# A change to a kernel

A Trainium2 kernel in raw Bass. Each change is traced through the code before it is run; then its result is given, and at the end why.

## The inputs

From the reference program:

~~~python
kernel_name = 'mk_vit_tower_d2_tok_img768_r4_a18938'
~~~

The reference program's inputs, by name, type and shape:

~~~text
x: float32 [64, 96, 96, 3]
L0_tok_gamma: float32 [3840]
L0_tok_beta: float32 [3840]
L0_tok_W: float32 [3840, 192]
L0_tok_b: float32 [192]
L0_attn_W_qkv: float32 [12, 16, 48]
L0_attn_b_qkv: float32 [12, 48]
L0_attn_W_out: float32 [192, 192]
L0_attn_b_out: float32 [192]
L0_ffn_qkv_w: float32 [192, 2304]
L0_ffn_qkv_b: float32 [2304]
L0_ffn_q_norm_w: float32 [64]
L0_ffn_q_norm_b: float32 [64]
L0_ffn_k_norm_w: float32 [64]
L0_ffn_k_norm_b: float32 [64]
L0_ffn_wg_w: float32 [192, 10]
L0_ffn_wg0_w: float32 [192, 2]
L0_ffn_wg1_w: float32 [192, 2]
L0_ffn_proj_w: float32 [768, 192]
L0_ffn_proj_b: float32 [192]
L1_attn_w_qkv: float32 [2304, 192]
L1_attn_w_out: float32 [192, 768]
L1_attn_b_out: float32 [192]
L1_attn_scale: float32 [12]
L1_ffn_w1: float32 [12, 192]
L1_ffn_w2: float32 [3072, 12]
L1_ffn_w_mfc: float32 [3072, 192]
L1_ffn_w_proj: float32 [192, 3072]
~~~

## The kernel

This version passes the check below. Parts that the changes do not touch are left out, as marked.

~~~python
from contextlib import ExitStack
import numpy as np
import concourse.bass as bass
from concourse import mybir
F32 = mybir.dt.float32
F32R = mybir.dt.float32r
BF16 = mybir.dt.bfloat16
F16 = mybir.dt.float16
U32 = mybir.dt.uint32
ALU = mybir.AluOpType
ACT = mybir.ActivationFunctionType
AX = mybir.AxisListType
IMAGES, SIDE, CHANNELS, PATCH = 64, 96, 3, 16
DIM, HEADS = 192, 12
PER_SIDE = SIDE // PATCH
TOKENS = PER_SIDE * PER_SIDE
GROUP_IMAGES = 3
GT = GROUP_IMAGES * TOKENS
GROUPS = 22
# ... lines 20 to 23 left out
WT = 8
# ... lines 25 to 35 left out
def build_in(nc, ins, out, ctx):
    def sem(name):
        return ctx.enter_context(nc.semaphore(name))
    base = (nc.sbuf_base + 63) // 64 * 64
    top = nc.sbuf_usable_end // 64 * 64
    class Plan:
        def __init__(self, at):
            self.at = (at + 31) // 32 * 32
        def __call__(self, name, shape, dtype=F32):
            size = int(np.prod(shape[1:])) * (2 if dtype in (BF16, F16) else 4)
            t = nc.alloc_sbuf_tensor_at(name, shape, dtype, offset=self.at)
            self.at = (self.at + size + 31) // 32 * 32
            assert self.at <= top, (name, self.at, top)
            return t
    fixed = Plan(base)
    h = fixed("h", [GT, GROUPS, DIM])
    ident = fixed("ident", [128, 128])
    ones = fixed("ones", [128, 128])
# ... lines 54 to 60 stand in the diff
    qk_affine = fixed("qk_affine", [128, 4])
    small_at = fixed.at
    wB = fixed("wB", [128, 3, 3, 128])
    oB = fixed("oB", [128, 3, DIM])
    oC = fixed("oC", [128, 6, DIM])
    oD_at = fixed.at
    oD = fixed("oD", [128, 6, DIM])
    out_bias = fixed("out_bias", [GT, 2, DIM])
    region = fixed.at
    QC = 2304 + GATES
    QD = 2304
    weights_at = (top - (4 * 4 * (QC + QD) + 64 * 10)) // 64 * 64
    wreg = Plan(weights_at)
    splitC = [wreg("wC_hi", [128, QC], F32R), wreg("wC_lo", [128, QC], F32R),
              wreg("wC_hi2", [128, QC], F32R), wreg("wC_lo2", [97, QC], F32R)]
# ... lines 76 to 79 left out
    bank = [ctx.enter_context(nc.psum_tensor(f"bank{i}", [128, 512], F32)) for i in range(8)]
    loaded = {n: sem("ld_" + n) for n in ("const", "small", "rawC", "rawD", "ffn", "rawU", "lastU", "wdn", "tokc", "tokw0",
# ... lines 82 to 93 left out
    B = Attention("B", shared, weights=wB, wout={"B": oB}, bias=None, image_of=image_of, row_of=row_of, loaded=loaded, **common)
    F = FeedForward(nc, sem, Plan(region), Plan(shared.end), Plan(small_at), oD_at, bank, h, ident, ones, loaded,
                    Plan(wD_at))
    CD = Attention("CD", shared, weights={"C": splitC, "D": splitD}, wout={"C": oC, "D": oD},
                   bias={"C": out_bias[:, 0, :], "D": out_bias[:, 1, :]}, qk_affine=qk_affine, head_scale=head_scale,
# ... lines 99 to 102 left out
    def _(sp):
        def constants():
            for dst, name in ((ident, "ident"), (owner_f, "owner"), (other_f, "other"), (image_of, "image_of"),
                              (row_of, "row_of")):
                sp.dma_start(dst[:, :], ins[name]).then_inc(loaded["const"], 16)
            sp.dma_start(wB[:, :, :, :], ins["wB"]).then_inc(loaded["small"], 16)
            for dst, name in ((oB[:, :, :], "oB"), (oC[:, :, :], "oC"), (oD[:, :, :], "oD"),
                              (out_bias[:, :, :], "out_bias"), (head_scale[:, :], "head_scale"),
                              (qk_affine[:, :], "qk_affine")):
                sp.dma_start(dst, ins[name]).then_inc(loaded["small"], 16)
# ... lines 113 to 115 left out
        sp.wait_ge(CD.s["O"], GROUPS)
# ... lines 117 to 125 left out
        both = CD.tensor(pe)
# ... lines 127 to 137 left out
    def _(act):
        act.preload_act_table_set("natural_log_exp_and_others")
        both = CD.scalar(act)
        first = B.scalar(act, both, beside=prep.scalar)
        pA.scalar(act, first)
        act.wait_ge(loaded["small"], 112)
# ... lines 144 to 152 left out
        both = CD.vector(dve)
# ... lines 154 to 172 left out
def phase_tokenizer(nc, ctx, sem, early, plan, bank, h, ones, loaded):
    class A:
        pass
    p = A()
# ... lines 177 to 186 left out
    bias = plan("A_bias", [GT, DIM])
    st = [plan(f"A_st{s}", [GT, 5]) for s in range(4)]
    s_w, s_rows, s_rows_sb, s_bias, s_sq, s_sum = (sem("A_" + n) for n in (
        "w", "rows", "rows_sb", "bias", "sq", "sum"))
# ... lines 191 to 214 left out
    def vector(dve, ahead):
        dve.wait_ge(loaded["tokc"], 64)
        for k in range(SHIFTS):
            weights_here(dve, k)
            for t in range(WT):
                scale = gb[:, k * WT + t, 0:1]
                if k == 0:
                    dve.tensor_scalar(w[:, t, 0:DIM], w5[:, 0, t, :], scale, None, ALU.mult).then_inc(s_w, 1)
                else:
                    dve.wait_ge(s_w, (k - 1) * WT + t + 1)
                    dve.scalar_tensor_tensor(out=w[:, t, 0:DIM], in0=w5[:, k, t, :], scalar=scale,
                                             in1=w[:, t, 0:DIM], op0=ALU.mult, op1=ALU.add).then_inc(s_w, 1)
        dve.tensor_copy(w[:, :, DIM:], seen[:, 1:2].unsqueeze(1).to_broadcast([WROWS, WT, 1])).then_inc(s_w, 1)
# ... lines 228 to 231 left out
        dve.scalar_tensor_tensor(out=w[:, :, 0:DIM], in0=wbank[0:WROWS, 0:DIM].unsqueeze(1).to_broadcast([WROWS, WT, DIM]),
                                 scalar=seen[:, 1:2], in1=w[:, :, 0:DIM], op0=ALU.mult, op1=ALU.add).then_inc(s_w, 1)
        dve.tensor_copy(bias[:, :], wbank[0:GT, 256:256 + DIM]).then_inc(s_bias, 1)
# ... lines 235 to 246 left out
        def finish(n):
            dve.wait_ge(s_rstd, n + 1)
            dve.scalar_tensor_tensor(out=h[:, n, :], in0=obank[n % 4][0:GT, 0:DIM], scalar=st[n % 4][:, 4:5],
                                     in1=bias[:, :], op0=ALU.mult, op1=ALU.add).then_inc(s_h, 1)
# ... lines 251 to 261 left out
    def scalar(act, ahead):
# ... lines 263 to 270 left out
        def root(n):
            t = st[n % 4]
            act.wait_ge(s_var, n + 1)
            act.activation(t[:, 3:4], t[:, 2:3], ACT.Ln, bias=1e-3, scale=-1.0).then_inc(s_log, 1)
            act.wait_ge(s_log, n + 1)
            act.activation(t[:, 4:5], t[:, 3:4], ACT.Exp, scale=-0.5).then_inc(s_rstd, 1)
# ... lines 277 to 319 left out
def weight_prep(nc, sem, plan, loaded, splitC, splitD):
# ... lines 321 to 323 left out
    QC = splitC[0].shape[1]
    QD = splitD[0].shape[1]
# ... lines 326 to 342 left out
    def vector(dve, g):
# ... lines 344 to 351 left out
        else:
            dve.wait_ge(s_mean, n + 1)
            m = mean[lo:hi, n, :].unsqueeze(2).to_broadcast([hi - lo, 24, 64])
# ... lines 355 to 402 left out
def after(eng, s, count):
    if count > 0:
        eng.wait_ge(s, count)
def attention_buffers(plan, limit, end):
# ... lines 407 to 416 left out
    b.xh = [plan(f"t_xh{s}", [128, 2, GT], F32R) for s in two]
    b.xl = [plan(f"t_xl{s}", [128, GT], F32R) for s in two]
    b.xe = [plan(f"t_xe{s}", [97, GT], F32R) for s in two]
    b.v = [plan(f"t_v{s}", [GT, 768 + GATES]) for s in range(4)]
    b.ss = [plan(f"t_ss{s}", [GT, 128]) for s in two]
    b.lg = [plan(f"t_lg{s}", [GT, 128]) for s in two]
    b.rn = [plan(f"t_rn{s}", [GT, 128]) for s in two]
    b.kS = [plan(f"t_kS{s}", [128, HEADS, GT]) for s in two]
# ... lines 425 to 441 left out
    b.sq = plan("t_sq", [GT, 1536])
# ... lines 443 to 445 left out
class Attention:
    gate_parts = 13
    gate_ops = 19
    def __init__(self, kind, buf, weights, wout, bias, nc, sem, bank, h, ident, ones, owner, other,
                 qk_affine=None, head_scale=None, image_of=None, row_of=None, tail=None, loaded=None,
# ... lines 451 to 454 left out
        self.kind, self.b, self.w, self.wout, self.bias = kind, buf, weights, wout, bias
# ... lines 456 to 460 left out
        small = kind == "B"
        self.n = GROUPS if small else 2 * GROUPS
        self.third = self.n - GROUPS
        self.image_of, self.row_of = image_of, row_of
        self.rows = 32 if small else 64
        self.per_tile = 128 // self.rows
        self.tiles = HEADS // self.per_tile
        self.qk_uses = 2 if small else 4
        self.qk_act = 2 if small else 4
        self.x_turns = self.n + 7 if tail else self.n
        self.turns = [("x", g, 0) for g in range(3)] + [("qk", 0, u) for u in range(self.qk_uses)]
        for g in range(self.n + 1) if small else ():
            before, more = g > 0, g + 1 < self.n
            self.turns += [("qk", g + 1, 0)] if more else []
            self.turns += [("p", g - 1, 0)] if before else []
            self.turns += [("x", g + 3, 0)] if g + 3 < self.n else []
            self.turns += [("p", g - 1, 1)] if before else []
            self.turns += [("qk", g + 1, 1)] if more else []
            self.turns += [("p", g - 1, 2)] if before else []
        for g in range(self.n + 1) if not small else ():
            before, more = g > 0, g + 1 < self.n
            self.turns += [("x", g + 3, 0)] if g + 3 < self.x_turns else []
            self.turns += [("p", g - 1, 0), ("p", g - 1, 1)] if before else []
            self.turns += [("qk", g + 1, 0)] if more else []
            self.turns += [("p", g - 1, 2)] if before else []
            self.turns += [("qk", g + 1, u) for u in range(1, self.qk_uses)] if more else []
        self.turns += [("x", n, 0) for n in range(self.n + 4, self.x_turns)]
        self.vd = 32 if small else 64
# ... lines 489 to 496 stand in the diff
        self.s_parts = 3 if small else 2
        self.max_parts = 3 if small else 4
    def at(self, g):
        return self.kind if self.kind == "B" else "C" if g < GROUPS else "D"
    def nth_of(self, g, second, third, k):
        return min(g, GROUPS) * second + max(g - GROUPS, 0) * third + k + 1 if g >= 0 else 0
    def split(self, g):
        return self.nth_of(g, 2, 1, 1 if self.at(g) == "C" else 0)
    def turned(self, what, g, n=0):
        return self.turns.index((what, g, n)) + 1 if g >= 0 else 0
    def by_vector(self, turn):
        kind = self.at(turn[1])
        return turn[0] == "qk" and (kind == "D" and turn[2] >= 2 or kind == "B" and turn[2] == 0)
    def banks_of(self, turn):
        if self.past and turn[0] == "x" and turn[1] < 3:
            return self.qbank
        return self.qkbank if self.qkbank and turn[0] == "qk" else self.tbank
    def place(self, at):
        banks = self.banks_of(self.turns[at])
        return sum(self.banks_of(t) is banks for t in self.turns[:at])
    def evacuated(self, eng, what, g, n=0, last_user=False, and_earlier=False):
        if g < 0:
            return
        at = self.turns.index((what, g, n))
        if last_user:
            banks = self.banks_of(self.turns[at])
            same = [i for i in range(at) if self.banks_of(self.turns[i]) is banks]
            if len(same) < len(banks):
                return
            at = same[-len(banks)]
        late = sum(self.by_vector(t) for t in self.turns[:at + 1])
        by_vector = self.by_vector(self.turns[at])
        if and_earlier or not by_vector:
            after(eng, self.s["Tev"], at + 1 - late)
        if late and (and_earlier or by_vector):
            after(eng, self.s["kev"], late)
    def turn_bank(self, what, g, n=0):
        at = self.turns.index((what, g, n))
        banks = self.banks_of(self.turns[at])
        return banks[self.place(at) % len(banks)]
    def scored(self, g):
        return nth(g, self.s_parts, self.s_parts - 1)
# ... lines 539 to 546 left out
    def vector(self, dve, ahead=None, beside=None):
# ... lines 548 to 559 left out
        def norm_apply(g):
# ... lines 561 to 563 left out
            self.evacuated(dve, "x", g - 2)
            if past and g < 2:
                after(dve, past.s["T"], past.turned("x", GROUPS - 2 + g))
# ... lines 567 to 573 left out
        def split_hi(g):
            k = g % 2
            self.evacuated(dve, "x", g)
            after(dve, s["Q"], nth(g - 2, self.q_per, self.q_per - 1))
            dve.tensor_copy(b.xh[k][:, :, :], b.xt[(g + self.base) % 3][:, 0:2, :]).then_inc(s["xh"], 1)
            if self.at(g) == "C":
                dve.tensor_copy(b.xe[k][0:LO, :], b.xt[(g + self.base) % 3][0:LO, 1, :]).then_inc(s["xh"], 1)
        def squares_sum(g, m):
            k = g % 2
            after(dve, s["sq"], nth(g, 2, m))
            v = b.sq[:, 768 * m:768 * m + 768]
            if self.at(g) == "C":
                dve.tensor_reduce(b.ss[k][:, 12 * m:12 * m + 12], v.rearrange("p (a d) -> p a d", d=64),
                                  AX.X, ALU.add).then_inc(s["ss"], 1)
            else:
                dve.tensor_reduce(b.ss[k][:, 64 * m:64 * m + 64], v.rearrange("p (d a) -> p d a", a=HEADS),
                                  AX.X, ALU.add).then_inc(s["ss"], 1)
        def normalise(g, m):
            k = g % 2
            v = b.raw[k][:, 768 * m:768 * m + 768].rearrange("p (a d) -> p a d", d=64)
            if self.at(g) == "C":
                after(dve, s["norm"], self.nth_of(g, 4, 8, 2 * m + 1))
                r = b.rn[k][:, 12 * m:12 * m + 12].unsqueeze(2).to_broadcast([GT, 12, 64])
            else:
                after(dve, s["norm"], self.nth_of(g, 4, 8, 4 * m + 3))
                r = b.rn[k][:, 64 * m:64 * m + 64].unsqueeze(1).to_broadcast([GT, 12, 64])
            dve.tensor_tensor(v, v, r, ALU.mult).then_inc(s["qn"], 1)
        def row_max(g, c):
            after(dve, s["S"], nth(g, self.s_parts, c if kind == "B" else c // 2))
# ... lines 603 to 607 left out
        def weigh(g, c):
# ... lines 609 to 613 left out
            if self.at(g) == "C":
                if c == 0:
                    after(dve, s["gate_d"], nth(g, self.gate_ops, self.gate_ops - 1))
                dve.tensor_tensor(b.rinv[:, sl], b.rinv[:, sl], b.gate[k][:, sl], ALU.mult)\
                   .then_inc(s["rg"], 1)
                after(dve, s["rg"], nth(g, 3, c))
            p = b.p[k][:, sl, :]
            dve.tensor_tensor(p, p, b.rinv[:, sl].unsqueeze(2).to_broadcast([GT, 4, GT]),
                              ALU.mult).then_inc(s["pn"], 1)
        def scale_q(g, u):
            after(dve, s["T"], self.turned("qk", g, u))
            if u == 2:
                after(dve, s["S"], self.scored(g - 2))
            t0 = 3 * (u - 2)
            src = self.turn_bank("qk", g, u)[:, 0:3 * GT].rearrange("p (a n) -> p a n", a=3)
            dve.tensor_tensor(b.qT[g % 2][:, t0:t0 + 3, :], src,
                              self.head_scale[:, 6 + t0:9 + t0].unsqueeze(2).to_broadcast([128, 3, GT]),
                              ALU.mult).then_inc(s["kev"], 1)
# ... lines 632 to 638 left out
        def tail_apply(f):
            if self.tail and 0 <= f < GROUPS:
                t, k, n = self.tail, f % 2, f + self.third + 7
                after(dve, t.s["rstd"], f + 1)
                after(dve, s["T"], self.turned("x", n - 2))
                for to, c in ((slice(256, 448), slice(0, DIM)), (slice(448, 512), slice(128, DIM))):
                    dve.tensor_scalar(b.xf[n % 2][:, to], self.h[:, f, c], t.mv[k][:, 0:1], t.rstd[k][:, 0:1],
                                      ALU.subtract, ALU.mult).then_inc(t.s["xf"], 1)
        def tail_split(f):
            if self.tail and 0 <= f < GROUPS:
                t, n = self.tail, f + self.third + 7
                x = b.xt[(n + self.base) % 3][:, 2:4, :]
                self.evacuated(dve, "x", n)
                dve.tensor_copy(t.xh[:, :, t.cols(f)], x).then_inc(t.s["xh"], 1)
                dve.tensor_reduce(t.pooled[:, :, 3 * f:3 * f + 3], x.rearrange("p a (m n) -> p a m n", n=TOKENS),
                                  AX.X, ALU.add).then_inc(t.s["pool"], 1)
        def spread_k(g):
# ... lines 656 to 665 stand in the diff
            if kind != "B":
                after(dve, s["hb"], nth(g, 1, 0))
            x = self.h[:, g % GROUPS, :]
            dve.tensor_tensor(x, self.pv[1][0:GT, 256:256 + DIM], x, ALU.add).then_inc(s["h"], 1)
        def values_in(g):
            after(dve, s["Q"], nth(g, 1, 0))
            after(dve, s["PV"], nth(g - 4, 1, 0))
            dve.tensor_copy(b.v[(g + self.base) % 4][:, 0:384], self.qbank[0][0:GT, 0:384])\
               .then_inc(s["Qev"], 1)
        def gates(g, part):
            k = g % 2
            gv, gs, g10 = b.g[k], b.gs[k], b.g10[k]
            logits = b.v[(g + self.base) % 4][:, 768:768 + GATES]
            pair = lambda t: t.rearrange("p (a c) -> p a c", c=2)
            first = (0, 4, 6, 7, 9, 10, 11, 12, 13, 14, 15, 16, 17)[part]
            if part:
                after(dve, s["gate_d"], nth(g, self.gate_ops, first - 1))
            if part == 0:
                after(dve, s["Qev"], nth(g, self.q_per, 5))
                dve.tensor_reduce(gs[:, 0:1], logits[:, 0:10], AX.X, ALU.max).then_inc(s["gate_d"], 1)
                dve.tensor_reduce(gs[:, 1:3], pair(logits[:, 10:14]), AX.X, ALU.max).then_inc(s["gate_d"], 1)
                after(dve, s["gate_d"], nth(g, self.gate_ops, 1))
                dve.tensor_scalar(gv[:, 0:10], logits[:, 0:10], gs[:, 0:1], None, ALU.subtract)\
                   .then_inc(s["gate_d"], 1)
                dve.tensor_tensor(pair(gv[:, 10:14]), pair(logits[:, 10:14]),
                                  gs[:, 1:3].unsqueeze(2).to_broadcast([GT, 2, 2]), ALU.subtract)\
                   .then_inc(s["gate_d"], 1)
            elif part == 1:
                after(dve, s["gate_a"], nth(g, 1, 0))
                dve.tensor_reduce(gs[:, 0:1], gv[:, 0:10], AX.X, ALU.add).then_inc(s["gate_d"], 1)
                dve.tensor_reduce(gs[:, 1:3], pair(gv[:, 10:14]), AX.X, ALU.add).then_inc(s["gate_d"], 1)
            elif part == 2:
                dve.reciprocal(gs[:, 3:6], gs[:, 0:3]).then_inc(s["gate_d"], 1)
            elif part == 3:
                dve.tensor_scalar(g10[:, 0:10], gv[:, 0:10], gs[:, 3:4], None, ALU.mult).then_inc(s["gate_d"], 1)
                dve.tensor_tensor(pair(gv[:, 10:14]), pair(gv[:, 10:14]),
                                  gs[:, 4:6].unsqueeze(2).to_broadcast([GT, 2, 2]), ALU.mult)\
                   .then_inc(s["gate_d"], 1)
            elif part == 4:
                dve.max(b.top[k][:, :], g10[:, :]).then_inc(s["gate_d"], 1)
            elif part == 5:
                dve.tensor_copy(b.pick[k][:, 0:2], b.top[k][:, 0:2]).then_inc(s["gate_d"], 1)
            elif part == 6:
                dve.match_replace(out=b.gone[k][:, :], in_to_replace=b.pick[k][:, :], in_values=g10[:, :],
                                  imm_value=-2.0).then_inc(s["gate_d"], 1)
            elif part == 7:
                dve.scalar_tensor_tensor(out=gv[:, 0:10], in0=b.gone[k][:, 0:10], scalar=-2.0, in1=g10[:, 0:10],
                                         op0=ALU.is_equal, op1=ALU.mult).then_inc(s["gate_d"], 1)
            elif part == 8:
                dve.tensor_reduce(gs[:, 6:7], gv[:, 0:10], AX.X, ALU.add).then_inc(s["gate_d"], 1)
            elif part == 9:
                dve.tensor_scalar(gs[:, 7:8], gs[:, 6:7], float(np.finfo(np.float32).eps), None, ALU.max)\
                   .then_inc(s["gate_d"], 1)
            elif part == 10:
                dve.reciprocal(gs[:, 8:9], gs[:, 7:8]).then_inc(s["gate_d"], 1)
            elif part == 11:
                dve.tensor_scalar(gs[:, 9:10], gs[:, 8:9], gv[:, 11:12], 4.0, ALU.mult, ALU.mult)\
                   .then_inc(s["gate_d"], 1)
            else:
                dve.tensor_scalar(b.gate[k][:, 2:12], gv[:, 0:10], gs[:, 9:10], None, ALU.mult)\
                   .then_inc(s["gate_d"], 1)
                dve.tensor_scalar(b.gate[k][:, 0:2], gv[:, 12:14], gv[:, 10:11], 4.0, ALU.mult, ALU.mult)\
                   .then_inc(s["gate_d"], 1)
        def begin():
            for k in range(2):
                dve.memset(b.xf[k][:, 0:384], 0.0).then_inc(s["init"], 1)
            yield
            for n in range(4):
                if n >= 2:
                    dve.wait_ge(s["init"], 2)
# ... lines 736 to 739 left out
            dve.wait_ge(self.loaded["small"], 112)
            for k in range(2):
                spare = b.xf[k][:, 0:384].rearrange("p (t c) -> p t c", c=128)
                dve.memset(spare[:, :, 64:65], 1.0).then_inc(s["init"], 1)
                dve.tensor_copy(spare[:, :, 65:68],
                                self.image_of[:, :].unsqueeze(1).to_broadcast([GT, 3, GROUP_IMAGES]))\
                   .then_inc(s["init"], 1)
            dve.tensor_scalar(self.w[:, :, 0, :], self.w[:, :, 0, :], float(DIM) ** -0.5, None, ALU.mult)\
               .then_inc(s["init"], 1)
# ... lines 749 to 756 left out
        def begin_beside():
            for k in range(2):
                dve.memset(b.xe[k][64:97, :].bitcast(F32), 0.0).then_inc(s["init"], 1)
                dve.memset(b.g10[k][:, :], -1.0).then_inc(s["init"], 1)
                dve.memset(b.pick[k][:, :], -1.0).then_inc(s["init"], 1)
            dve.wait_ge(s["init"], 6)
            for k in range(2):
                dve.memset(b.xe[k][64:65, :].bitcast(F32), 1.0).then_inc(s["init"], 1)
                dve.memset(b.xe[k][96:97, :].bitcast(F32), 1.0).then_inc(s["init"], 1)
            dve.tensor_scalar(self.qk_affine[:, 0:2], self.qk_affine[:, 0:2], 0.125, None, ALU.mult)\
               .then_inc(s["init"], 1)
            dve.reciprocal(self.head_scale[:, 6:12], self.head_scale[:, 0:6]).then_inc(s["init"], 1)
# ... lines 769 to 889 left out
    def gpsimd(self, pool):
        s, b = self.s, self.b
        self.prep.finished(pool, 5, 6)
        def squares(g, m):
            k = g % 2
            after(pool, s["Qev"], nth(g, self.q_per, 2 * m + 1))
            after(pool, s["ss"], nth(g - 1, 2, m))
            after(pool, s["xl"], nth(min(g + 1, self.n - 1), 2, 1))
            v = b.raw[k][:, 768 * m:768 * m + 768]
            sq = b.sq[:, 768 * m:768 * m + 768]
            if self.at(g) == "D":
                v = v.rearrange("p (a d) -> p a d", d=64)
                sq = sq.rearrange("p (d a) -> p a d", a=HEADS)
            pool.tensor_tensor(sq, v, v, ALU.mult).then_inc(s["sq"], 1)
        def split_lo(g):
            k = g % 2
            after(pool, s["xh"], self.nth_of(g, 2, 1, 0))
            after(pool, s["xl"], nth(g - 1, 2, 1))
            after(pool, s["sq"], nth(g - 2, 2, 1))
            pool.tensor_tensor(b.xl[k][:, :], b.xt[(g + self.base) % 3][:, 0, :], b.xh[k][:, 0, :].bitcast(F32), ALU.subtract)\
                .then_inc(s["xl"], 1)
            after(pool, s["xl"], nth(g, 2, 0))
            pool.tensor_tensor(b.xh[k][LO:128, 1, :], b.xt[(g + self.base) % 3][LO:128, 1, :], b.xh[k][LO:128, 1, :].bitcast(F32),
                               ALU.subtract).then_inc(s["xl"], 1)
        def add_bias(g):
            after(pool, s["xf"], nth(g, 1, 0))
            h = self.h[:, g % GROUPS, :]
            pool.tensor_tensor(h, h, self.bias[self.at(g)], ALU.add).then_inc(s["hb"], 1)
        def tail_lo(f):
            if self.tail and 0 <= f < GROUPS:
                t, x, c = self.tail, b.xt[(f + self.third + 7 + self.base) % 3], self.tail.cols(f)
                after(pool, t.s["xh"], f + 1)
                after(pool, t.s["xl"], 2 * f)
                pool.tensor_tensor(t.xl[:, c], x[:, 2, :], t.xh[:, 0, c].bitcast(F32), ALU.subtract)\
                    .then_inc(t.s["xl"], 1)
                after(pool, t.s["xl"], 2 * f + 1)
                pool.tensor_tensor(t.xh[LO:128, 1, c], x[LO:128, 3, :], t.xh[LO:128, 1, c].bitcast(F32),
                                   ALU.subtract).then_inc(t.s["xl"], 1)
        def second(g):
            after(pool, s["xf"], nth(g, 1, 0))
            after(pool, s["T"], self.turned("x", g - 2))
            x = b.xf[g % 2]
            pool.tensor_copy(x[:, DIM:256], x[:, 128:DIM]).then_inc(s["xd"], 1)
# ... lines 933 to 936 left out
        after(pool, s["xl"], nth(1, 2, 1))
        second(2)
        for g in range(-2, self.n + 1):
            if self.tail:
                after(pool, self.tail.s["xl"], 2 * (g - self.third - 4))
# ... lines 942 to 950 left out
            if g == self.n - 3:
                after(pool, s["Q"], nth(self.n - 1, self.q_per, self.q_per - 1))
                after(pool, self.tail.s["xl"], 2 * (g - self.third - 3))
# ... lines 954 to 956 left out
            if g == self.n - 2:
                after(pool, self.tail.s["xl"], 2 * (g - self.third - 3))
# ... lines 959 to 962 left out
    def scalar(self, act, ahead=None, beside=None):
        s, b, kind, past = self.s, self.b, self.kind, self.past
        def norm_root(g):
            k = g % 2
            after(act, s["mv"], nth(g, 1, 0))
            act.activation(b.logv[k][:, :], b.mv[k][:, 1:2], ACT.Ln, bias=1e-5).then_inc(s["log"], 1)
            after(act, s["log"], nth(g, 1, 0))
            act.activation(b.rstd[k][:, :], b.logv[k][:, :], ACT.Exp, scale=-0.5).then_inc(s["rstd"], 1)
        def copy_x(g):
            after(act, s["T"], self.turned("x", g))
            t = self.turn_bank("x", g)
# ... lines 974 to 976 left out
            elif kind != "B":
                after(act, s["xl"], nth(g - 3, 2, 1))
                after(act, s["xh"], self.split(g - 3))
            f = g - self.third - 7
            if self.tail and f >= 0:
                hi = 4
                after(act, self.tail.s["xl"], 2 * (f - 2))
                after(act, self.tail.s["xh"], f - 2)
# ... lines 985 to 987 left out
        def tail_root(f):
            if self.tail and 0 <= f < GROUPS:
                t, k = self.tail, f % 2
                after(act, t.s["mv"], f + 1)
                act.activation(t.logv[k][:, :], t.mv[k][:, 1:2], ACT.Ln, bias=1e-5).then_inc(t.s["log"], 1)
                after(act, t.s["log"], f + 1)
                act.activation(t.rstd[k][:, :], t.logv[k][:, :], ACT.Exp, scale=-0.5).then_inc(t.s["rstd"], 1)
        def copy_chunk(g, c):
            k = g % 2
            after(act, s["Q"], nth(g, self.q_per, c))
            src = self.qbank[c % 2]
            if c < 4:
                if c == 0:
                    after(act, s["T"], self.turned("qk", g - 2, self.qk_uses - 1))
                    if g == 0:
                        self.prep.finished(act, 5, 6)
                act.copy(b.raw[k][:, 384 * c:384 * c + 384], src[0:GT, 0:384]).then_inc(s["Qev"], 1)
            else:
                if c == 4:
# ... lines 1007 to 1009 left out
                    if self.at(g - 4) == "C":
                        after(act, s["gate_d"], nth(g - 4, self.gate_ops, self.gate_ops - 1))
                w = 384 + (GATES if self.at(g) == "C" and c == 5 else 0)
                act.copy(b.v[(g + self.base) % 4][:, 384 * (c - 4):384 * (c - 4) + w], src[0:GT, 0:w]).then_inc(s["Qev"], 1)
        def roots(g, m):
            k = g % 2
            if self.at(g) == "C":
                after(act, s["ss"], nth(g, 2, m))
                sl = slice(12 * m, 12 * m + 12)
                act.activation(b.lg[k][:, sl], b.ss[k][:, sl], ACT.Ln, bias=1e-5, scale=1.0 / 64).then_inc(s["norm"], 1)
                after(act, s["norm"], self.nth_of(g, 4, 8, 2 * m))
                act.activation(b.rn[k][:, sl], b.lg[k][:, sl], ACT.Exp, scale=-0.5).then_inc(s["norm"], 1)
            else:
                after(act, s["ss"], nth(g, 2, m))
                sl = slice(64 * m, 64 * m + 64)
                act.activation(b.lg[k][:, sl], b.ss[k][:, sl], ACT.Ln, bias=1e-19).then_inc(s["norm"], 1)
                after(act, s["norm"], self.nth_of(g, 4, 8, 4 * m))
                act.activation(b.rn[k][:, sl], b.lg[k][:, sl], ACT.Exp, scale=0.5).then_inc(s["norm"], 1)
                after(act, s["norm"], self.nth_of(g, 4, 8, 4 * m + 1))
# ... lines 1029 to 1034 stand in the diff
                after(act, s["S"], self.scored(g - 2))
            src = self.turn_bank("qk", g, u)[:, 0:3 * GT].rearrange("p (a n) -> p a n", a=3)
            to, t0, n = (b.kS, 3 * u, 0) if u < self.qk_uses // 2 else (b.qT, 3 * (u - self.qk_uses // 2), 2)
            to = to[g % 2][:, t0:t0 + 3, :]
            if self.at(g) == "C":
                act.activation(to, src, ACT.Identity, scale=self.qk_affine[:, n:n + 1],
                               bias=self.qk_affine[:, n + 1:n + 2]).then_inc(s["Tev"], 1)
            else:
                act.copy(to, src).then_inc(s["Tev"], 1)
        def exps(g, c):
            after(act, s["max"], nth(g, self.max_parts, c if c < 2 else self.max_parts - 1))
            if c == 0:
                after(act, s["T"], self.turned("p", g - 2, 2))
            for n in range(4):
                m = 4 * c + n
                act.activation(b.p[g % 2][:, m, :], self.scores_of(g, m), ACT.Exp,
                               bias=b.nmax[:, m:m + 1], accum_out=b.rsum[:, m:m + 1]).then_inc(s["exp"], 1)
        def copy_p(g, c):
            after(act, s["T"], self.turned("p", g, c))
            if c == 0:
                after(act, s["PV"], nth(g - 1, len(self.pv_split), len(self.pv_split) - 1))
            src = self.turn_bank("p", g, c)[0:GT, 0:4 * GT]
            act.copy(b.pT[:, 4 * c:4 * c + 4, :], src.rearrange("p (a n) -> p a n", a=4)).then_inc(s["Tev"], 1)
        def copy_o(g, n):
            w, t0 = self.pv_split[n], 4 * n
            after(act, s["PV"], nth(g, len(self.pv_split), n))
            if n == 0:
                after(act, s["O"], nth(g - 1, 1, 0))
            act.copy(b.oT[:, t0:t0 + w, :], self.pv[n][:, 0:w * GT].rearrange("p (a n) -> p a n", a=w))\
               .then_inc(s["PVev"], 1)
        def gate_exp(g):
            k = g % 2
            after(act, s["gate_d"], nth(g, self.gate_ops, 3))
            act.activation(b.g[k][:, 0:GATES], b.g[k][:, 0:GATES], ACT.Exp).then_inc(s["gate_a"], 1)
        def begin():
            for n in range(4):
                norm_root(n)
                yield
            act.wait_ge(s["init"], self.inits)
            for n in range(2):
                copy_x(n)
                yield
            for n in range(2):
                if n == 0:
# ... lines 1079 to 1084 stand in the diff
            act.wait_ge(s["init"], self.inits)
            norm_root(0)
            norm_root(1)
            yield
            copy_x(0)
            norm_root(2)
            norm_root(3)
            yield
            copy_x(1)
            yield
            copy_chunk(0, 0)
            copy_chunk(0, 1)
            yield
            copy_chunk(0, 2)
            copy_chunk(0, 3)
# ... lines 1100 to 1113 left out
            gate_exp(0)
            copy_chunk(1, 4)
            copy_chunk(1, 5)
            yield
            for u in range(4):
                copy_qk(0, u)
            roots(1, 0)
            norm_root(5)
            yield
        for _ in begin() if kind == "B" else begin_beside():
            yield
        def next_begins(g, place):
            if (g, place) in ((18, 1), (20, 0), (20, 2), (21, 0), (21, 1), (21, 2), (22, 0), (22, 1), (22, 2)):
                next(ahead)
        for g in range(GROUPS + 2) if kind == "B" else ():
            this, before = g < GROUPS, 0 < g <= GROUPS
            if this:
                exps(g, 0)
            if g >= 2:
                copy_o(g - 2, 0)
            if before:
                copy_p(g - 1, 0)
# ... lines 1136 to 1141 stand in the diff
                copy_p(g - 1, 1)
            if g + 1 < GROUPS:
                copy_qk(g + 1, 1)
            if g and g + 5 < GROUPS:
                norm_root(g + 5)
            next_begins(g, 1)
            if this:
                exps(g, 2)
            if before:
                copy_p(g - 1, 2)
            beside(act, g)
            next_begins(g, 2)
        if kind == "B":
            return
        def keep_tile(g, place):
            if self.tail and (g - self.n, place) in self.tail.KEEP_PLACES:
                after(act, s["ss"], nth(self.n - 1, 2, 1))
# ... lines 1159 to 1223 left out
    def tensor(self, pe, ahead=None):
        s, b, kind, past = self.s, self.b, self.kind, self.past
        I = self.ident
        def turn_x(g):
            k = g % 2
            t = self.turn_bank("x", g)
# ... lines 1230 to 1232 left out
            else:
                after(pe, s["xf"], nth(g, 1, 0))
                if kind != "B":
                    after(pe, s["xd"], nth(g, 1, 0))
# ... lines 1237 to 1240 left out
            self.evacuated(pe, "x", g, last_user=True)
            if past and g == 0:
                after(pe, past.s["Qev"], GROUPS)
            if past and g == 1:
                past.evacuated(pe, "qk", GROUPS - 1, 1)
# ... lines 1246 to 1249 left out
            mm.then_inc(s["T"], 1)
        def project(g, c):
# ... lines 1252 to 1254 left out
            if kind == "B":
                self.evacuated(pe, "x", g)
# ... lines 1257 to 1261 left out
            if g == 0 and c < 2:
                self.evacuated(pe, "x", c)
            if g == 1 and c == 0:
                self.evacuated(pe, "x", 2)
            if c == 0:
                if g == 0:
                    self.prep.finished(pe, 3, 4)
                if g == GROUPS:
                    self.prep.finished(pe, 5, 6)
                after(pe, s["xh"], self.split(g))
                after(pe, s["xl"], nth(g, 2, 1))
            n = 384 + (GATES if self.at(g) == "C" and c == 5 else 0)
            cols = slice(384 * c, 384 * c + n)
            o = dst[0:GT, 0:n]
            hi, lo, hi2, lo2 = self.w[self.at(g)]
            last = b.xe[k][0:97, :] if self.at(g) == "C" else b.xh[k][:, 1, :]
            pe.matmul(o, b.xh[k][:, 0, :], hi[:, cols], start=True, stop=False)
            pe.matmul(o, b.xh[k][:, 0, :], lo[:, cols], start=False, stop=False)
            pe.matmul(o, b.xl[k][:, :], hi[:, cols], start=False, stop=False)
            pe.matmul(o, b.xh[k][:, 1, :], hi2[:, cols], start=False, stop=False)
            pe.matmul(o, last, lo2[:, cols], start=False, stop=True).then_inc(s["Q"], 1)
        def turn_qk(g, u):
            k = g % 2
# ... lines 1285 to 1290 stand in the diff
            for n in range(3):
                o = bank[:, n * GT:(n + 1) * GT]
                if kind == "B":
                    mm = pe.matmul(o, self.w[:, n, u, :], b.xt[(g + self.base) % 3][:, n, :], start=True, stop=True)
                else:
                    mm = pe.transpose(o, b.raw[k][:, 128 * (3 * u + n):128 * (3 * u + n + 1)], I[0:GT, 0:GT])
            mm.then_inc(s["T"], 1)
# ... lines 1298 to 1303 stand in the diff
                return
            if g == 0 and c == 0:
                pe.wait_ge(self.masked, 2)
            after(pe, s["exp"], 12 * g + 8 * c)
            tiles, heads = (4 * c, 4) if c == 0 else (4, 2)
            for t in self.sbank:
                pe.matmul(t[0:GT, 0:heads * GT], self.owner[:, :], self.other[:, 0:heads * GT], start=True, stop=True,
                          skip_group_check=True)
            for n in range(heads):
                for j in range(2):
                    lo, hi = self.head_rows(j)
                    mm = pe.matmul(self.sbank[j][0:GT, n * GT:(n + 1) * GT], b.qT[g % 2][lo:hi, tiles + n, :],
                                   b.kS[g % 2][lo:hi, tiles + n, :], start=False, stop=True, skip_group_check=True)
            mm.then_inc(s["S"], 1)
        def turn_p(g, c):
            t = self.turn_bank("p", g, c)
            self.evacuated(pe, "p", g, c, last_user=True)
# ... lines 1321 to 1323 left out
            mm.then_inc(s["T"], 1)
        def values(g, n):
# ... lines 1326 to 1330 left out
            self.evacuated(pe, "p", g, 1 if per == 2 and n == 0 else 2)
# ... lines 1332 to 1339 left out
        def output(g):
# ... lines 1341 to 1345 left out
            mm.then_inc(s["O"], 1)
        if kind == "B":
            pe.wait_ge(self.loaded["const"], 80)
            pe.wait_ge(self.loaded["small"], 112)
        after(pe, s["init"], self.inits)
# ... lines 1351 to 1451 left out
class FeedForward:
    NT = GROUPS * GT
    NI = GROUPS * GROUP_IMAGES
    BITS = 30
# ... lines 1456 to 1465 left out
    def __init__(self, nc, sem, plan, late, small, small_end, bank, h, ident, ones, loaded, weights):
        self.h, self.ident, self.bank, self.loaded = h, ident, bank, loaded
        two = range(2)
        late_at, first_raw_at, above = late.at, small.at, weights.at
        self.xh = late("f_xh", [128, 2, self.NT], F32R)
        self.xl = late("f_xl", [128, self.NT], F32R)
# ... lines 1472 to 1479 left out
        self.small = late("f_small", [128, 24])
# ... lines 1481 to 1483 left out
        self.both = late("f_both", [128, 128], F16)
# ... lines 1485 to 1490 left out
        self.raw = [raw_of(small, 0), raw_of(over, 1)]
        assert small.at <= small_end and over.at <= above, (small.at, small_end, over.at, above)
# ... lines 1493 to 1513 left out
        self.slots = [slot(plan, n) for n in range(3)] + [slot(small, 3)]
        assert small.at <= small_end
        self.oT = [small(f"f_oT{n}", [128, unit]) for n in two]
        below = Plan_at(small, first_raw_at)
# ... lines 1518 to 1529 left out
        names = ("stats mv log rstd xf xh xl pool layers c1s max pre exp cand count step "
                 "base eq across total padding mT mTev early relu up hid hi lo dn high low h oT back").split()
# ... lines 1532 to 1582 left out
    def early_up(self, pe, j):
# ... lines 1584 to 1586 left out
        if j < self.BESIDE:
            pe.wait_ge(s["xl"], 2 * (g0 + n))
# ... lines 1589 to 1616 left out
    def tensor_select(self, pe):
        s, sm = self.s, self.small
# ... lines 1619 to 1668 left out
    def scalar_select(self, act):
        s, sm = self.s, self.small
        act.wait_ge(s["layers"], 1)
        act.activation(self.c1[:, 0:IMAGES], self.bank[6][0:12, 0:IMAGES], ACT.Relu, scale=1.0 / TOKENS)\
# ... lines 1673 to 1676 left out
        for c in range(self.half // 512):
            act.activation(self.p[:, 512 * c:512 * c + 512], self.bank[c][:, :], ACT.Exp, bias=sm[:, 7:8],
# ... lines 1679 to 1688 left out
        for q in range(3):
            act.wait_ge(s["mT"], q + 1)
            for a in range(2):
                src = self.bank[q][:, :].rearrange("p (t a n) -> p t a n", a=2, n=IMAGES)
                act.copy(into[:, 4 * q:4 * q + 4, a, 0:IMAGES], src[:, :, a, :]).then_inc(s["mTev"], 1)
# ... lines 1694 to 1704 left out
    def vector_select(self, dve):
        s, sm, w = self.s, self.small, self.word
# ... lines 1707 to 1777 left out
    def project_up(self, pe, bank, g0, n, t):
# ... lines 1779 to 1782 left out
        pe.matmul(o, hi[:, f], self.xh[:, 0, cols], start=True, stop=False)
        pe.matmul(o, lo[:, f], self.xh[:, 0, cols], start=False, stop=False)
        pe.matmul(o, hi[:, f], self.xl[:, cols], start=False, stop=False)
        pe.matmul(o, hi2[:, f], self.xh[:, 1, cols], start=False, stop=False)
        return pe.matmul(o, lo2[:, f], self.xh[:, 1, cols], start=False, stop=True)
# ... lines 1788 to 1798 left out
        m, bank, past = self.live(i)
# ... lines 1800 to 1805 left out
    def tensor_mlp(self, pe):
        s = self.s
        order = self.order
        def down(m):
# ... lines 1810 to 1815 left out
            x, xl = self.hid_hi[m % 4][:, 0:w], self.hid_lo[m % 4][:, 0:w]
# ... lines 1817 to 1821 left out
            pe.matmul(low, self.wd[:, t, 0:128], xl, start=False, stop=last, skip_group_check=True)
            pe.matmul(high, self.wd[:, t, 128:256], xl, start=False, stop=last, skip_group_check=True)\
# ... lines 1824 to 1849 left out
    def vector_mlp(self, dve):
# ... lines 1851 to 1872 left out
        for m, (u, g0, n, t) in enumerate(self.order):
# ... lines 1874 to 1878 left out
            split = lambda t: t[:, 0:w].rearrange("p (a n) -> p a n", n=TOKENS)
            spread = lambda t: t.unsqueeze(2).to_broadcast([128, ni, TOKENS])
            a, q, at = t // 12, t % 12 // 4, 128 * (t % 4) + 64 * (t // 12) + i0
            if m in self.spilled:
# ... lines 1883 to 1885 left out
                dve.tensor_tensor(split(self.hid[m % 4]), split(self.slots[self.slot(self.stores + k)]),
                                  spread(self.bank[q][:, at:at + ni]), ALU.mult).then_inc(s["hid"], 1)
            else:
# ... lines 1889 to 1892 left out
                dve.scalar_tensor_tensor(out=split(self.hid[m % 4]), in0=split(bank), scalar=0.0,
# ... lines 1894 to 1948 left out
def layouts(x, L0_tok_gamma, L0_tok_beta, L0_tok_W, L0_tok_b, L0_attn_W_qkv, L0_attn_b_qkv, L0_attn_W_out,
# ... lines 1950 to 1954 left out
    A = {}
# ... lines 1956 to 1959 left out
    seen = np.repeat(seen.reshape(-1), CHANNELS)
# ... lines 1961 to 1969 left out
    assert at.shape == (WROWS, WT)
# ... lines 1971 to 1976 left out
    xt = by_row(np.ascontiguousarray(tokens.T))
    ends = np.cumsum([0] + BATCHES) * GT
    A["x"] = np.concatenate([xt[:, :, a:b].reshape(WROWS, -1) for a, b in zip(ends, ends[1:])], 1)
    def by_shift(v):
        v = np.asarray(v).reshape(PATCH, PATCH, SHIFTS, CHANNELS, -1)
        o = np.zeros((SHIFTS, WIN, WIN, CHANNELS, v.shape[-1]), f)
# ... lines 1983 to 1985 left out
    A["tok_w"] = by_shift(L0_tok_W)
    gb = by_shift(np.stack([np.asarray(L0_tok_gamma), np.asarray(L0_tok_beta)], 1))
    A["tok_gb"] = np.ascontiguousarray(gb.reshape(WROWS, SHIFTS * WT, 2))
    A["tok_seen"] = np.stack([np.array(times, f) / FEATS, np.array(times, f) / FEATS], 1)
    A["tok_b"] = np.stack([np.zeros(DIM, f), np.asarray(L0_tok_b)])
    pick = np.zeros((2, 3, 128), f)
    pick[:, 0, 0:2] = np.eye(2)
    pick[0, 1] = -1.0
    pick[1, 2] = 1.0
    A["tok_pick"] = pick
    w = np.zeros((128, 3, 3, 4, 32), f)
    KQV = [1, 0, 2]
# ... lines 1998 to 2001 left out
    src = np.asarray(L0_attn_W_qkv).reshape(3, 4, 16, 3, 16)[:, :, :, KQV]
    for j in range(4):
        w[16 * j:16 * j + 16, :, :, j, :16] = src[:, j].transpose(1, 0, 2, 3)
# ... lines 2005 to 2011 left out
    A["wB"] = w.reshape(128, 3, 3, 128)
# ... lines 2013 to 2015 left out
    A["oB"] = np.ascontiguousarray(o.reshape(3, 128, DIM).transpose(1, 0, 2))
# ... lines 2017 to 2022 left out
    A["wC"] = wc
    A["oC"] = np.ascontiguousarray(np.asarray(L0_ffn_proj_w).reshape(6, 128, DIM).transpose(1, 0, 2))
    A["qk_affine"] = np.ascontiguousarray(np.stack([np.tile(np.asarray(v), 2) for v in (
        L0_ffn_k_norm_w, L0_ffn_k_norm_b, L0_ffn_q_norm_w, L0_ffn_q_norm_b)], 1))
    A["wD"] = np.ascontiguousarray(by_rows(np.ascontiguousarray(np.asarray(L1_attn_w_qkv).T)))
    A["oD"] = np.ascontiguousarray(np.asarray(L1_attn_w_out).T.reshape(6, 128, DIM).transpose(1, 0, 2))
    sc = np.repeat(np.asarray(L1_attn_scale).reshape(HEADS)[ROWS].reshape(6, 2), 64, 1).T
    A["head_scale"] = np.ascontiguousarray(np.concatenate([sc, np.ones((128, 6), f)], 1))
    A["out_bias"] = np.broadcast_to(np.stack([np.asarray(L0_ffn_proj_b), np.asarray(L1_attn_b_out)])[None],
                                    (GT, 2, DIM)).copy()
    A["w1"] = np.ascontiguousarray(np.asarray(L1_ffn_w1).T)
    A["w2"] = np.ascontiguousarray(np.asarray(L1_ffn_w2).T)
    A["w_mfc"] = np.ascontiguousarray(np.asarray(L1_ffn_w_mfc).T)
    A["w_proj"] = np.ascontiguousarray(np.asarray(L1_ffn_w_proj).T.reshape(HT, 128, DIM).transpose(1, 0, 2))
    lower, upper = np.eye(128, k=64, dtype=f), np.eye(128, k=-64, dtype=f)
    A["halves"] = np.ascontiguousarray(np.stack([lower + upper, lower + upper + np.eye(128, dtype=f), lower], 1))
    A["bits"] = np.tile(np.array([1 << (FeedForward.BITS - 1 - n) for n in range(FeedForward.BITS)], np.uint32), (128, 1))
    A["ident"] = np.eye(128, dtype=f)
# ... lines 2041 to 2047 stand in the diff
def kernel(**inputs):
    import concourse.bacc as bacc
    from concourse.bass_utils import run_bass_kernel_spmd
    arrays = layouts(**inputs)
    nc = bacc.Bacc("TRN2", target_bir_lowering=False, num_devices=1)
    ins = {name: nc.dram_tensor(f"in_{name}", a.shape, mybir.dt.from_np(a.dtype), kind="ExternalInput").ap()
           for name, a in arrays.items()}
    out = nc.dram_tensor("out_tokens", (IMAGES, TOKENS, DIM), F32, kind="ExternalOutput").ap()
    build(nc, ins, out)
    r = run_bass_kernel_spmd(nc, [{f"in_{name}": a for name, a in arrays.items()}], core_ids=[0])
    return r.results[0]["out_tokens"]
~~~

## The check

Each version is built for the chip and then run in the instruction-level simulator with its race detector on. The run must end, and the outputs must be finite and agree with the reference within bounds. A version can fail by a data race, a semaphore race, a deadlock, NaN or inf, wrong values, a read of memory that it has not written, or a refusal by the build. The simulator fills memory that was never written with NaN and refuses most reads of bytes that still belong to an earlier tile.

## Change 1, to the kernel above

~~~diff
--- before.py
+++ after.py
@@ -54,7 +54,7 @@
     owner_f = fixed("owner_f", [128, GT])
     other_f = fixed("other_f", [128, 4 * GT])
     image_of = fixed("image_of", [GT, GROUP_IMAGES])
-    row_of = fixed("row_of", [128, 4])
+    row_of = fixed("row_of", [128, 5])
     owner = fixed("owner", [128, GT], BF16)
     other = fixed("other", [128, 4 * GT], BF16)
     head_scale = fixed("head_scale", [128, 12])
@@ -489,8 +489,8 @@
         self.q_per = 1 if small else 6
         self.pv_split = [3] if small else [4, 2]
         names = ("stats mv log rstd xf xd T Tev xh xl Q Qev sq ss norm qn S max exp rinv rg pn PV PVev "
-                 "O h hb kev gate_d gate_a init").split()
-        absent = "xd xh xl sq ss norm qn rg hb gate_d gate_a".split() if small else ()
+                 "O h hb kev k4 gate_d gate_a init").split()
+        absent = "xd xh xl sq ss norm qn rg hb gate_d gate_a".split() if small else ["k4"]
         self.s = {n: sem(f"{kind}_{n}") for n in names if n not in absent}
         self.x_tiles = 3 if small else 2
         self.inits = 7 if small else 12
@@ -656,10 +656,10 @@
             after(dve, s["T"], self.turned("qk", g, 0))
             after(dve, s["S"], self.scored(g - 2))
             src = self.turn_bank("qk", g, 0)[:, 0:3 * GT].rearrange("p (t n) -> p t n", t=3)
-            shape = [128, 3, 4, GT]
-            dve.tensor_tensor(b.kS[g % 2][:, :, :].rearrange("p (t j) n -> p t j n", j=4),
+            shape = [128, 3, 3, GT]
+            dve.tensor_tensor(b.kS[g % 2][:, :, :].rearrange("p (t j) n -> p t j n", j=4)[:, :, 0:3, :],
                               src.unsqueeze(2).to_broadcast(shape),
-                              self.row_of[:, :].unsqueeze(1).unsqueeze(3).to_broadcast(shape),
+                              self.row_of[:, 0:3].unsqueeze(1).unsqueeze(3).to_broadcast(shape),
                               ALU.mult).then_inc(s["kev"], 1)
         def residual(g):
             after(dve, s["O"], nth(g, 1, 0))
@@ -1029,6 +1029,13 @@
                 act.activation(b.lg[k][:, sl], b.rn[k][:, sl], ACT.Ln, bias=1e-8).then_inc(s["norm"], 1)
                 after(act, s["norm"], self.nth_of(g, 4, 8, 4 * m + 2))
                 act.activation(b.rn[k][:, sl], b.lg[k][:, sl], ACT.Exp, scale=-0.5).then_inc(s["norm"], 1)
+        def spread_fourth(g):
+            self.evacuated(act, "qk", g, 0)
+            after(act, s["S"], self.scored(g - 2))
+            src = self.turn_bank("qk", g, 0)[:, 0:3 * GT].rearrange("p (a n) -> p a n", a=3)
+            to = b.kS[g % 2][:, :, :].rearrange("p (t j) n -> p t j n", j=4)[:, :, 3, :]
+            act.activation(to, src, ACT.Identity, scale=self.row_of[:, 3:4], bias=self.row_of[:, 4:5])\
+               .then_inc(s["k4"], 1)
         def copy_qk(g, u):
             after(act, s["T"], self.turned("qk", g, u))
             if u == (kind == "B"):
@@ -1079,6 +1086,7 @@
                     copy_x(2)
                 norm_root(n + 4)
                 yield
+            spread_fourth(0)
             copy_qk(0, 1)
             yield
         def begin_beside():
@@ -1136,6 +1144,8 @@
             if g + 3 < GROUPS:
                 copy_x(g + 3)
             next_begins(g, 0)
+            if g + 1 < GROUPS:
+                spread_fourth(g + 1)
             if this:
                 exps(g, 1)
             if before:
@@ -1285,6 +1295,8 @@
             bank = self.turn_bank("qk", g, u)
             self.evacuated(pe, "qk", g, u, last_user=True)
             if kind == "B":
+                if u == 1:
+                    pe.wait_ge(s["k4"], g + 1)
                 self.evacuated(pe, "x", g)
             else:
                 after(pe, s["qn"], nth(g, 2, u // 2))
@@ -1298,6 +1310,7 @@
         def scores(g, c):
             self.evacuated(pe, "qk", g, self.qk_uses - 1, and_earlier=True)
             if kind == "B":
+                pe.wait_ge(s["k4"], g + 1)
                 after(pe, s["exp"], nth(g, 12, 4 * c - 1) - 4)
                 pe.matmul(self.sbank[(3 * g + c) % 2][0:GT, 0:4 * GT], b.qT[g % 2][:, c, :],
                           b.kS[g % 2][:, 4 * c:4 * c + 4, :], start=True, stop=True).then_inc(s["S"], 1)
@@ -2041,7 +2054,7 @@
     def full_depth(t):
         return np.concatenate([t, np.zeros((128 - GROUP_IMAGES, t.shape[1]), t.dtype)])
     A["image_of"] = np.repeat(np.eye(GROUP_IMAGES, dtype=f), TOKENS, 0)
-    A["row_of"] = np.repeat(np.eye(4, dtype=f), 32, 0)
+    A["row_of"] = np.pad(np.repeat(np.eye(4, dtype=f), 32, 0), ((0, 0), (0, 1)))
     A["owner"] = full_depth(np.repeat(np.eye(GROUP_IMAGES, dtype=f), TOKENS, 1))
     A["other"] = full_depth(np.tile(np.repeat((1 - np.eye(GROUP_IMAGES)) * MASKED, TOKENS, 1), (1, 4)).astype(f))
     return A
~~~

### Trace

1. The hunks, in order.
 - `row_of` grows from `[128, 4]` to `[128, 5]`.
 - Semaphore `k4` is created for B and absent for CD.
 - `spread_k` on VectorE writes j = 0..2 of each four tiles of `kS`, no longer j = 3.
 - New ScalarE `spread_fourth(g)` writes j = 3 from the same PSUM bank and increments `k4`.
 - It is called once in B's `begin` before `copy_qk(0, 1)`.
 - It is called in each B trip with g + 1 < 22, after `next_begins(g, 0)` and before `exps(g, 1)`.
 - TensorE waits `k4 >= g + 1` in `turn_qk(g, 1)`.
 - TensorE also waits `k4 >= g + 1` in B's `scores`.
 - Host array `row_of` gets a fifth zero column.

2. Space and load. `Plan` rounds each size to 32 bytes: 4 floats take 16, rounded to 32; 5 floats take 20, rounded to 32. No later offset moves. The DMA is `dst[:, :]` from `ins[name]`, and the DRAM tensor takes `a.shape`, so both sides are [128, 5]. The pad `((0, 0), (0, 1))` adds zeros on the right and keeps the dtype. Column 3 is one on partitions 96..127, column 4 is zero everywhere.

3. Index cover of `kS`, 12 tiles. VectorE: t = 0..2, j = 0..2 gives tiles 0,1,2,4,5,6,8,9,10. ScalarE: `[:, :, 3, :]` gives 3,7,11. Together all twelve, none twice. The factor for tile 4t+j is `row_of[:, j]` as before; ScalarE computes src * column 3 + 0. The numbers are the same.

4. Operand legality. `spread_fourth` reads `[128, 3, GT]` from PSUM and writes `[128, 3, GT]` SBUF fp32, with [128,1] pointer scale and bias; GT is 108. ScalarE may read PSUM. The Trainium skill's ScalarE page gives exactly `func(scale * in + bias)` with such operands, and says cheap functions such as identity are filler in every set. CD's `copy_qk` uses the same function. VectorE's output now has three free dims that do not merge (3, 3, 108), while its inputs already had three free dims (t, broadcast j, n). The output needs no more dims than those inputs.

5. Names. CD's `absent` becomes `["k4"]`; every added use of `s["k4"]` is under `kind == "B"` or in the B loop and B `begin`. No KeyError. One more semaphore is used; the full count cannot be formed.

6. Does ScalarE read the bank while VectorE does? `evacuated(act, "qk", g, 0)`: `by_vector` is true for B with u = 0. For g = 0, late = 1, wait `kev >= 1`; for g = 10, 11; for g = 21, 22. `kev` is incremented by `spread_k(g)` itself, so VectorE has finished reading. TensorE had finished earlier, since `spread_k` waited T. This also orders the `row_of` load and the two engines' `kS` writes.

7. Can TensorE overwrite the bank before ScalarE has read? Bank reuse by `last_user=True` for qk(g, 0) waits only `kev`, so the added `k4` wait must cover the next user. If qk turns shared `tbank` with x and p, then p(g-2, 0) or x(g+2) could come next without it. The assignment of `qkbank` is left out. The printed hint: CD's first x turns use its `qbank`, and turn_x(1) waits `past.evacuated(pe, "qk", GROUPS - 1, 1)`, beside turn_x(0) waiting `past.s["Qev"]`. So one CD projection bank is B's values bank and the other one held B's qk turns, consistent with a separate `qkbank`. With one bank, qk(g, 1) is the next user and waits `k4 >= g + 1`. With two, qk(g+1, 0) is, and that wait stands earlier in the same queue. Both close.

8. WAR on `kS[g % 2]`. `after(act, s["S"], self.scored(g - 2))`: for g = 2 this is nth(0, 3, 2) = 3 scores, for g = 21 it is 60. Group g-2's readers have completed. RAW: scores(g, c) waits `k4 >= g + 1`: 1, 11, 22. `k4` has a single incrementer, ScalarE, 22 times in group order, so no other increment can meet a wait.

9. Deadlock at the start. ScalarE now waits `kev >= 1` before `copy_qk(0, 1)`. That copy waits T of qk(0, 1), which with one qk bank already waited `kev >= 1`. ScalarE has already done copy_x(0..2) and its roots. TensorE's wait for `k4 >= 1` depends only on this step.

10. Deadlock in trip g = 10. ScalarE: exps(10,0), copy_o(8), copy_p(9,0), copy_x(13), then spread_fourth(11), then exps(10,1). It needs `kev >= 12`, hence T of qk(11,0), first in TensorE's turn order for that trip, and S of group 9, all scored before. Does VectorE place spread_k(11) behind something that needs exps(10,1)? VectorE's loop is left out. TensorE's qk(11,0) precedes p(9,0), x(13) and p(9,1), so an early `spread_k` fits. TensorE's qk(11,1) waits `k4 >= 12`; everything ScalarE does before that concerns turns placed earlier, such as x(13). Scores(11,0) needs exp 12*11 - 4 = 128, that is exps(10,1), but belongs after qk(11,1).

11. Trip g = 20. ScalarE runs `next_begins(20, 0)`, which is CD copy_x(0), before spread_fourth(21). CD turn_x(0) needs B `Qev >= 22`. If TensorE placed that turn after qk(21, 1), which now waits `k4 >= 22`, a cycle would result. The placement is left out. CD copy_x(1) sits at (20, 2), after copy_qk(21, 1), matching its wait on that copy, which suggests that both queues follow the same places; no printed line shows a cycle.

12. Last trip and after. At g = 21, g + 1 < 22 fails, so no extra call. Turn qk(21, 1) has waited `k4 >= 22` before CD takes the bank. CD's ScalarE writes of `kS` follow on the same queue, and score waits ran before them.

13. Weighing. Values, cover, space, semaphores and operand shapes close. The riskiest new access is ScalarE's second read of the qk bank, closed by `pe.wait_ge(s["k4"], g + 1)` in `turn_qk` if `qkbank` is separate, as the CD hand-over indicates. The remaining doubt is a cycle through unprinted issue orders near trips g and 20. The version is expected to pass.

Verdict before the run: it passes the check (chance of passing: 75 in 100).

### Result

The version passed the check. It also gave the right result on a Trainium2 chip.

## Why change 1 passed

A near version failed with a data race:

~~~text
PsumBankConflict: PSUM bank conflict (core 0): Activation READ(bank1) and the earlier DVE READ(bank1) both use PSUM bank 1, partitions 0-31, and nothing orders them: the earlier instruction is DVE instruction #162 and engine Activation is only synchronized with DVE instructions through #161.
Prior Instruction I-15752 : DVE TensorTensor wait:S[B_T]>=6 out=[dt.float32@t_kS1_107_set:[[1296, 128], [432, 3], [1, 324]]] in=[dt.float32@bank1_set:[[512, 128], [108, 3], [0, 3], [1, 108]], dt.float32@row_of_55_set:[[5, 128], [0, 3], [1, 3], [0, 108]]] op=AluOpType.mult  update:S[B_kev]++1
[cut]
~~~

From that version to this one:

~~~diff
--- before.py
+++ after.py
@@ -1031,5 +1031,5 @@
                 act.activation(b.rn[k][:, sl], b.lg[k][:, sl], ACT.Exp, scale=-0.5).then_inc(s["norm"], 1)
         def spread_fourth(g):
-            after(act, s["T"], self.turned("qk", g, 0))
+            self.evacuated(act, "qk", g, 0)
             after(act, s["S"], self.scored(g - 2))
             src = self.turn_bank("qk", g, 0)[:, 0:3 * GT].rearrange("p (a n) -> p a n", a=3)
@@ -1138,6 +1138,4 @@
             if this:
                 exps(g, 0)
-            if g + 1 < GROUPS:
-                spread_fourth(g + 1)
             if g >= 2:
                 copy_o(g - 2, 0)
@@ -1147,4 +1145,6 @@
                 copy_x(g + 3)
             next_begins(g, 0)
+            if g + 1 < GROUPS:
+                spread_fourth(g + 1)
             if this:
                 exps(g, 1)
~~~

The easiest break was the new ScalarE read of the qk bank, which `spread_k` on VectorE reads too. The Trainium skill's PSUM page gives the rule: two different engines on one bank and quadrant collide, reads against reads included, so ordering only against TensorE's write is not enough.

Here `self.evacuated(act, "qk", g, 0)` takes the `by_vector` branch and waits `kev >= g + 1`. `kev` is raised by the VectorE read itself, so ScalarE starts after it.

The near version waited on `T` instead, which releases both readers together. Its message names the pair: DVE TensorTensor writing `t_kS1` from `bank1`, with `wait:S[B_T]>=6`, and an Activation read of `bank1` synchronised only through DVE #161, one short of #162. T = 6 is qk(1, 0) in `self.turns`, so g = 1.

That version also called `spread_fourth(g + 1)` right after `exps(g, 0)`. The later place likely only spares ScalarE from stalling on `kev`; its separate effect is not run.

Reuse of the bank by TensorE is held by `pe.wait_ge(s["k4"], g + 1)` in `turn_qk`.

The trace in hindsight. The forecast was right. Step 6 decided it: the `kev` wait, recounted as 1, 11 and 22, puts ScalarE's read after VectorE's. Step 4 is false where it says the output has "three free dims that do not merge (3, 3, 108)": j steps 108 over a run of 108, and the near version's message, whose `spread_k` is the same, prints `[432, 3], [1, 324]`, two free dims. Steps 7, 10 and 11 rested on left-out lines: the `qkbank` assignment, VectorE's loop and the CD turn placement. The pass settles the doubts about a cycle near trips g and 20 and about reuse of the bank, though not how many banks `qkbank` has.

To carry over. When part of a PSUM evacuation moves to a second engine and both engines read one bank and quadrant, check that the two readers are ordered against each other, here by a wait on the first reader's own completion semaphore, and not just after the matmul, and that the next TensorE write into the bank is ordered after both readers.
